# A change to a kernel

A Trainium2 kernel in raw Bass. Each change is traced through the code before it is run; then its result is given, and at the end why.

## The inputs

The reference program's inputs, by name, type and shape:

~~~text
L0_attn_a_x: float32 [1, 2048, 128]
L0_attn_a_Wq: float32 [128, 128]
L0_attn_a_bq: float32 [128]
L0_attn_a_Wk: float32 [128, 128]
L0_attn_a_bk: float32 [128]
L0_attn_a_Wv: float32 [128, 128]
L0_attn_a_bv: float32 [128]
L0_attn_a_Wp: float32 [128, 128]
L0_attn_a_bp: float32 [128]
L0_attn_b_W_qkv: float32 [128, 384]
L0_attn_b_b_qkv: float32 [384]
L0_attn_b_W_out: float32 [128, 128]
L0_attn_b_b_out: float32 [128]
L0_ffn_W_r: float32 [128, 128]
L0_ffn_W_k: float32 [128, 128]
L0_ffn_W_v: float32 [128, 128]
L0_ffn_mu_r: float32 [128]
L0_ffn_mu_k: float32 [128]
~~~

## The kernel

This version passes the check below. Parts that the changes do not touch are left out, as marked.

~~~python
from contextlib import ExitStack
import numpy as np
import concourse.bass as bass
from concourse import mybir
F32 = mybir.dt.float32
BF16 = mybir.dt.bfloat16
ALU = mybir.AluOpType
ACT = mybir.ActivationFunctionType
AX_X = mybir.AxisListType.X
P = 128
S = 2048
H, HD = 16, 8
TILES = S // P
CHUNK = 512
CHUNKS = S // CHUNK
TPC = CHUNK // P
HG = 4
GROUPS = H // HG
UNITS = GROUPS * CHUNKS
STEPS = TILES
ROWS = HG * TPC
# ... lines 22 to 27 stand in the diff
ITEMS = HG * STEPS + 2
TOTAL_ITEMS = UNITS * ITEMS
TURN_STEP = 3
RING = 4
VW = HD + 1
STRIP = 32
PARTS_Q = (0, 0, 1, 0, 2, 1)
PARTS_K = (0, 1, 0, 2, 0, 1)
MROW = 64
SCALE = float(1.0 / np.sqrt(HD))
EPS = 1e-5
ROPE_BASE = 10000.0
(BQ, BK, BQ_SWAP, BK_SWAP, MU_R, MU_K, BV, BP, B_OUT, B_QKV) = range(10)
N_COLS = 6
N_ROWS = 12
def build(nc, x_in, wq, bq, wk, bk, wv, bv, wp, bp, w_qkv, b_qkv, w_out, b_out,
          w_r, w_k, w_v, mu_r, mu_k, cos_t, sin_t, zero_rows, out):
    with ExitStack() as ctx:
        def sb(name, shape, dt):
            return ctx.enter_context(nc.sbuf_tensor(name, shape, dt))
        def sem(name):
            return ctx.enter_context(nc.semaphore(name))
        psum = ctx.enter_context(nc.psum_tensor("psum", [P, 8, CHUNK], F32))
        x = sb("x", [P, TILES, P], F32)
        xnT = sb("xnT", [P, 1 + S], F32)
        attn = sb("attn", [P, TILES, P], F32)
        xn = attn
        kst = sb("kst", [P, 2 * HG * S], BF16)
        qst = sb("qst", [P, 2, HG, CHUNKS, CHUNK], BF16)
        qflat = qst[:].rearrange("p a j c t -> p (a j c t)")
        probs = sb("probs", [P, RING, HG * CHUNK], F32)
        v_all = sb("v_all", [P, GROUPS * TILES * HG * VW], F32)
        v_unit = sb("v_unit", [P, TILES, HG, STRIP], F32)
        o_unit = sb("o_unit", [P, CHUNK], F32)
        parts = [sb("k_parts", [P, 3, S], BF16), sb("q_parts", [P, 3, S], BF16)]
        def in_probs(slot, half):
            return probs[:, slot, half * 2 * CHUNK:(half + 1) * 2 * CHUNK].rearrange("p (b t) -> p b t", b=2)
        cos = probs[:, 0, :]
        sin = probs[:, 1, :]
        comb = in_probs(2, 0)
# ... lines 68 to 74 stand in the diff
        act2 = in_probs(2, 0)
        qkv = kst[:].bitcast(F32)[:, 0:TILES * 3 * P].rearrange("p (n e) -> p n e", n=TILES)
        prod = probs
        hs = qflat.bitcast(F32)[:, 0:TILES * H * H].rearrange("p (n e) -> p n e", n=TILES)
        he = qflat.bitcast(F32)[:, TILES * H * H:2 * TILES * H * H].rearrange("p (n e) -> p n e", n=TILES)
        ctx_raw = parts[0][:].rearrange("p s t -> p (s t)").bitcast(F32)[:, 0:TPC * P].rearrange(
# ... lines 81 to 83 left out
        hrden = sb("hrden", [P, TPC * H], F32)
        wa = sb("wa", [P, 4, P], F32)
        wsw = sb("wsw", [P, 2, P], F32)
        wqkv = sb("wqkv", [P, 3 * P], F32)
# ... lines 88 to 93 stand in the diff
        bcast = sb("bcast", [P, 3, P], F32)
        ident = sb("ident", [P, P], F32)
        ident_b = sb("ident_b", [P, P], BF16)
        ones_row = sb("ones_row", [1, P], F32)
# ... lines 98 to 101 left out
        stats = sb("stats", [P, TILES, 6], F32)
        mv = sb("mv", [P, TILES, 2], F32)
        veps = sb("veps", [P, TILES], F32)
        std = sb("std", [P, TILES], F32)
        rstd = sb("rstd", [P, TILES], F32)
        mpart = sb("mpart", [P, ROWS * KC], F32)
        nmax = sb("nmax", [P, ROWS], F32)
        nmax_r = sb("nmax_r", [P, 2, ROWS], F32)
        nmax_p = sb("nmax_p", [P, ROWS, 3], BF16)
        o_tok = sb("o_tok", [P, TPC * HG, VW], F32)
# ... lines 112 to 124 stand in the diff
        weights_done = sem("weights_done")
        vectors_done = sem("vectors_done")
        dve_step = sem("dve_step")
        var_ready = sem("var_ready")
# ... lines 129 to 131 left out
        turned_copied = sem("turned_copied")
        proj_ready = sem("proj_ready")
        comb_ready = sem("comb_ready")
        hi_ready = sem("hi_ready")
        resid_ready = sem("resid_ready")
        mid_ready = sem("mid_ready")
        lo_ready = sem("lo_ready")
# ... lines 139 to 141 left out
        stack_loading = sem("stack_loading")
        stacks_ready = sem("stacks_ready")
# ... lines 144 to 162 left out
        ctx_ready = sem("ctx_ready")
        xb_ready = sem("xb_ready")
        op_ready = sem("op_ready")
        bias_step = sem("bias_step")
# ... lines 167 to 172 stand in the diff
        act_ready = sem("act_ready")
        kv_ready = sem("kv_ready")
        stored = sem("stored")
        MSTEPS = 6
        def turn_bank(c):
            return psum[:, c % 2, :]
        def proj_bank(n):
            return psum[:, 2 + n % 2, :]
# ... lines 181 to 205 left out
        def max_item(unit, half):
            if isinstance(unit, int) and unit == 0:
                return half
            return unit * ITEMS + (2 + HG * MAX_STEPS[half] + HG - 1 + half - ITEMS)
        def slot(unit, t, j):
            return item(0 if has_next_unit(unit) else UNITS - 1, t, j) % SLOTS
        def sm_banks(kc):
            return psum[:, SLOTS + 2 * kc:SLOTS + 2 + 2 * kc, :].rearrange("p b t -> p (b t)")
        acc = psum[:, 7, :]
        def max_rows(bank):
            return psum[MROW:MROW + 3, bank, :].bitcast(BF16)
        def max_slot(unit, half):
            first = isinstance(unit, int) and unit == 0
            return (half if first else item(0, MAX_STEPS[half], HG - 1) - 1) % SLOTS
        def turned_slot(last):
            return ((TOTAL_ITEMS if last else item(0, TURN_STEP, HG - 1)) + 1) % SLOTS
        def k_cols(unit, j, first, n):
# ... lines 223 to 230 stand in the diff
                body(unit, True, True, True)
            body(UNITS - 2, True, False, True)
            body(UNITS - 1, False, False, True)
        block = ctx.enter_context(nc.Block())
        @block.sync
# ... lines 236 to 242 stand in the diff
            sp.dma_start(wout[:], w_out).then_inc(w_loaded, 16)
            for i, w in enumerate((w_r, w_k, w_v)):
                sp.dma_start(wf_in[:, i, :], w).then_inc(w_loaded, 16)
            sp.dma_start(cos, cos_t).then_inc(trig_loaded, 16)
            sp.dma_start(sin, sin_t).then_inc(trig_loaded, 16)
            for n in range(2 * CHUNKS):
                c, kq = n // 2, n % 2
                sp.wait_ge(lo_ready, n + 1)
                cs = slice(c * CHUNK, (c + 1) * CHUNK)
# ... lines 252 to 275 stand in the diff
                sp.dma_start(dst, x[:, c * TPC:(c + 1) * TPC, :]).then_inc(stored, 16)
            sp.wait_ge(stored, 16 * CHUNKS)
        @block.gpsimd
        def _(pool):
            def row(slot, src):
                pool.dma_start(rows[0:1, slot, :], src).then_inc(rows_loaded, 16)
            for slot, v in ((BQ, bq), (BK, bk), (BV, bv), (BP, bp), (B_OUT, b_out), (MU_R, mu_r), (MU_K, mu_k)):
                row(slot, v.rearrange("(a d) -> a d", a=1))
            pool.dma_start(rows[0:1, B_QKV:N_ROWS, :].rearrange("p k d -> p (k d)"),
                           b_qkv.rearrange("(a d) -> a d", a=1)).then_inc(rows_loaded, 16)
            pool.memset(ident[:], 0.0).then_inc(pool_step, 1)
            pool.memset(ones_row[:], 1.0).then_inc(pool_step, 1)
            pool.wait_ge(pool_step, 2)
            pool.affine_select(out=ident[:], in_=ident[:], compare_op=ALU.not_equal, fill=1.0, base=0,
# ... lines 290 to 306 stand in the diff
                    pool.tensor_copy(
                        v_unit[:, first:first + n, :, 0:VW],
                        v_all[:, bass.ds((unit // CHUNKS) * (TILES * HG * VW) + first * HG * VW, n * HG * VW)
                              ].rearrange("p (t j e) -> p t j e", t=n, j=HG)).then_inc(v_unit_ready, 1)
# ... lines 311 to 314 left out
            pool.tensor_tensor(bias_left[:, 0, :], b_row, bias_row[:, 0, :], ALU.subtract).then_inc(bias_step, 1)
# ... lines 316 to 318 left out
            pool.tensor_tensor(bias_left[:, 1, :], bias_left[:, 0, :], bias_row[:, 1, :],
                               ALU.subtract).then_inc(bias_step, 1)
# ... lines 321 to 325 left out
            pool.tensor_tensor(x[:], x[:], bcast[:, 2, :].unsqueeze(1).to_broadcast([P, TILES, P]),
                               ALU.add).then_inc(xb_ready, 1)
        @block.scalar
        def _(act):
            act.sem_inc(ring_taken, SLOTS)
            def weights():
                act.wait_ge(w_loaded, 9 * 16)
                for i in range(2):
                    pair = wa[:, i, :].rearrange("p (n two) -> p n two", two=2)
                    swap = wsw[:, i, :].rearrange("p (n two) -> p n two", two=2)
                    act.copy(swap[:, :, 0], pair[:, :, 1])
# ... lines 337 to 345 stand in the diff
                act.wait_ge(turned, n + 1)
                act.copy(xnT[:, 1 + c * CHUNK:1 + (c + 1) * CHUNK], turn_bank(c)).then_inc(turned_copied, 1)
            def split():
                for n in range(2 * CHUNKS + 1):
                    if n < 2 * CHUNKS:
                        c, kq = n // 2, n % 2
                        act.wait_ge(comb_ready, n + 1)
                        act.copy(parts[kq][:, 0, c * CHUNK:(c + 1) * CHUNK], comb[:, n % 2, :]).then_inc(hi_ready, 1)
                    if n >= 1:
                        c, kq = (n - 1) // 2, (n - 1) % 2
                        act.wait_ge(resid_ready, n)
                        act.copy(parts[kq][:, 1, c * CHUNK:(c + 1) * CHUNK],
                                 resid[:, (n - 1) % 2, :]).then_inc(mid_ready, 1)
            def copy_max(unit, half):
                act.wait_ge(ring_ready, max_item(unit, half) + 1)
                act.copy(qst[MROW:MROW + 3, bass.ds((unit // CHUNKS) % 2, 1), 2 * half:2 * half + 2,
                             bass.ds(unit % CHUNKS, 1), :],
                         max_rows(max_slot(unit, half)).rearrange("p (a j c t) -> p a j c t", a=1, j=2, c=1)
                         ).then_inc(ring_taken, 1)
            def copy_acc(unit):
                act.wait_ge(pv_done, unit * STEPS + (STEPS + RING))
# ... lines 367 to 372 left out
            def unit_body(unit, has_next, has_second, has_before):
                for t in range(STEPS):
                    for j in range(HG):
# ... lines 376 to 380 left out
                        if j == 0:
                            act.wait_ge(pv_done, unit * STEPS + (t + 1))
                        act.activation(probs[:, t % RING, j * CHUNK:(j + 1) * CHUNK], psum[:, slot(unit, t, j), :],
                                       ACT.Exp, scale=SCALE).then_inc(ring_taken, 1)
# ... lines 385 to 389 left out
            def ffn(f):
                for c in range(CHUNKS):
                    n = CHUNKS * f + c
                    act.wait_ge(rk_ready, n + 1)
                    if c >= 2:
                        act.wait_ge(x_new, CHUNKS * (2 * f + 1) + c - 1)
                        act.wait_ge(kv_ready, n - 1)
                    act.activation(gate[:, c % 2, :], proj_bank(c), ACT.Sigmoid).then_inc(gate_ready, 1)
# ... lines 398 to 400 left out
            def head_attention():
                def exps(c):
                    act.wait_ge(hs_ready, c + 1)
                    act.activation(he[:, c * TPC:(c + 1) * TPC, :], hs[:, c * TPC:(c + 1) * TPC, :],
                                   ACT.Exp, scale=SCALE).then_inc(he_ready, 1)
                for c in range(CHUNKS):
                    for n in range(TPC * c, TPC * (c + 1)):
                        act.wait_ge(qkv_ready, n + 1)
                        act.copy(qkv[:, n, :], qkv_bank(n)).then_inc(qkv_copied, 1)
                    if c >= 1:
# ... lines 411 to 418 stand in the diff
            copy_acc(UNITS - 1)
            copy_turned_output(UNITS - 1, True)
            finish_attention(CHUNKS)
# ... lines 422 to 429 left out
        def _(dve):
            steps = [0]
            def step(ins):
                steps[0] += 1
                ins.then_inc(dve_step, 1)
# ... lines 435 to 466 stand in the diff
                for n in range(TILES):
                    last = dve.tensor_scalar(xn[:, n, :], x[:, n, :], mv[:, n, 0:1], rstd[:, n:n + 1],
                                             ALU.subtract, ALU.mult)
                    if n % TPC == TPC - 1:
                        last.then_inc(xn_ready, 1)
            def projections():
                col = (BK, BQ)
                def combine(n):
                    c, kq = n // 2, n % 2
                    cs = slice(c * CHUNK, (c + 1) * CHUNK)
                    dve.wait_ge(proj_ready, n + 1)
                    bias = cols[:, col[kq]:col[kq] + 1]
                    if n >= 1:
                        dve.wait_ge(comb_ready, n)
                    dve.scalar_tensor_tensor(out=rope1, in0=proj_bank(n), scalar=bias, in1=cos[:, cs],
                                             op0=ALU.add, op1=ALU.mult)
                    done = step(dve.scalar_tensor_tensor(
                        out=rope2, in0=swap_bank(n), scalar=cols[:, col[kq] + 2:col[kq] + 3],
                        in1=sin[:, cs], op0=ALU.add, op1=ALU.mult))
                    dve.wait_ge(dve_step, done)
                    if n >= 2:
# ... lines 488 to 515 stand in the diff
                        for i in range(TPC):
                            last = dve.tensor_tensor(
                                v_dst[:, TPC * c + i, :, :, 0:HD],
                                out_bank(c)[:, i * P:(i + 1) * P].rearrange("p (g j d) -> p g j d", g=GROUPS, j=HG),
                                bcast[:, 0, :].rearrange("p (g j d) -> p g j d", g=GROUPS, j=HG), ALU.add)
                        last.then_inc(v_used, 1)
            def take_max(unit, r, kc):
                dve.wait_ge(sm_ready, unit * ROWS * KC + (KC * r + kc + 1))
                if r == 0 and kc == 0 and not (isinstance(unit, int) and unit == 0):
                    dve.wait_ge(max_step, unit * MSTEPS - (MSTEPS - 1))
                dve.tensor_reduce(mpart[:, KC * r + kc:KC * r + kc + 1], sm_banks(kc), AX_X,
                                  ALU.max).then_inc(sm_free, 1)
            def max_parts(unit, i):
                def wait_step(k):
                    dve.wait_ge(max_step, unit * MSTEPS + k)
                if i == 0:
                    dve.wait_ge(sm_free, unit * ROWS * KC + (ROWS * KC + 2))
                    dve.tensor_reduce(nmax[:], mpart[:].rearrange("p (r k) -> p r k", k=KC), AX_X, ALU.max,
# ... lines 534 to 537 left out
                if i == 2:
                    wait_step(2)
                    dve.tensor_tensor(nmax_r[:, 0, :], nmax[:], nmax_p[:, :, 0], ALU.subtract).then_inc(max_step, 1)
# ... lines 541 to 543 left out
                if i == 4:
                    wait_step(4)
                    dve.tensor_tensor(nmax_r[:, 1, :], nmax_r[:, 0, :], nmax_p[:, :, 1],
                                      ALU.subtract).then_inc(max_step, 1)
# ... lines 548 to 550 left out
            def norm_recip(unit):
                dve.wait_ge(o_taken, unit + 1)
                dve.reciprocal(rden[:].unsqueeze(2), o_tok[:, :, HD:VW]).then_inc(rden_ready, 1)
            def norm_mul(unit):
                dve.wait_ge(rden_ready, unit + 1)
                dve.tensor_tensor(
                    attn[:, bass.ds((unit % CHUNKS) * TPC, TPC), bass.ds((unit // CHUNKS) * (HG * HD), HG * HD)
                         ].rearrange("p q (j d) -> p q j d", j=HG),
                    o_tok[:, :, 0:HD].rearrange("p (q j) d -> p q j d", q=TPC),
                    rden[:].rearrange("p (q j e) -> p q j e", q=TPC, e=1).to_broadcast([P, TPC, HG, HD]),
# ... lines 561 to 570 stand in the diff
                        if has_before and t == TURN_STEP + 1 and kc == 1:
                            norm_mul(unit - 1)
                        k = (t - (STEPS - LEAD)) * KC + kc + 1
# ... lines 574 to 586 stand in the diff
                norm_recip(UNITS - 1)
                norm_mul(UNITS - 1)
            def head_attention():
                head = qkv.rearrange("p n (h e) -> p n h e", h=H)
                done = {}
# ... lines 592 to 596 left out
                def products(i, kind, n):
# ... lines 598 to 600 left out
                    if kind == "qk":
                        dve.wait_ge(qkv_copied, n + 1)
                        shape = [P, HD, H, H]
                        in0 = head[:, n, :, 0:HD].rearrange("p h d -> p d h").unsqueeze(3).to_broadcast(shape)
# ... lines 605 to 613 left out
                    dve.tensor_tensor(dst, in0, in1, ALU.mult).then_inc(prod_ready, 1)
                def sums(i, kind, n):
# ... lines 616 to 618 left out
                    dve.tensor_reduce(ctx_raw[:, n % TPC, :], prod[:, i % RING, :].rearrange("p (g s) -> p s g", g=H),
                                      AX_X, ALU.add).then_inc(dve_summed, 1)
                def shift(i, c):
# ... lines 622 to 624 left out
                    dve.wait_ge(dve_step, got)
                    dve.tensor_tensor(hs[:, c * TPC:(c + 1) * TPC, :].rearrange("p n (h g) -> p (n h) g", h=H), sc,
                                      hmax[:].unsqueeze(2).to_broadcast([P, TPC * H, H]),
                                      ALU.subtract).then_inc(hs_ready, 1)
                def denominators(c):
# ... lines 630 to 634 left out
                    dve.wait_ge(dve_step, got)
                    done[c] = step(dve.reciprocal(hrden[:], hden[:]))
                def divide(i, c):
                    mine = TPC - dve_tiles(c)
                    dve.wait_ge(dve_step, done[c])
                    for raw, a, b, last in ((out_bank(c), 0, mine, i - dve_tiles(c)),
                                            (ctx_raw.rearrange("p n d -> p (n d)"), mine, TPC, i)):
                        wait_summed(last)
# ... lines 643 to 662 left out
            def output_projection(a):
                dve.wait_ge(xb_ready, a + 1)
                for c in range(CHUNKS):
# ... lines 666 to 684 stand in the diff
                    dve.wait_ge(kv_ready, CHUNKS * a + c + 1)
                    dve.wait_ge(gate_ready, CHUNKS * a + c + 1)
                    done = step(dve.tensor_tensor(gate[:, c % 2, :], out_bank(c), gate[:, c % 2, :], ALU.mult))
                    dve.wait_ge(dve_step, done)
                    xc = x[:, c * TPC:(c + 1) * TPC, :].rearrange("p n d -> p (n d)")
                    dve.tensor_tensor(xc, gate[:, c % 2, :], xc, ALU.add).then_inc(x_new, 1)
                for c in range(CHUNKS + 1):
                    if c < CHUNKS:
# ... lines 693 to 698 stand in the diff
            attention()
            output_projection(0)
            layer_norm(1)
# ... lines 702 to 708 left out
        def _(pe):
            pe.sem_inc(pv_done, RING)
            pe.wait_ge(ident_ready, 1)
            def setup():
                pe.wait_ge(w_loaded, 9 * 16)
                for i in range(3):
                    last = pe.transpose(out_bank(1)[:, i * P:(i + 1) * P], wf_in[:, i, :], ident[:])
                last.then_inc(weights_turned, 1)
                pe.wait_ge(rows_done, 1)
                for i in range(N_COLS):
                    pe.matmul(out_bank(0)[:, i:i + 1], rows[0:1, i, :], ones_row[0:1, 0:1], start=True, stop=True)
                for i in range(3):
                    last = pe.matmul(swap_bank(1)[:, i * P:(i + 1) * P], ones_row[:], rows[0:1, N_COLS + i, :],
                                     start=True, stop=True)
                last.then_inc(vectors_spread, 1)
            def turn(tile_of, n, c):
                if c >= 2:
                    pe.wait_ge(turned_copied, n - 1)
                for i in range(TPC):
                    last = pe.transpose(turn_bank(c)[:, i * P:(i + 1) * P], tile_of(TPC * c + i), ident[:])
                last.then_inc(turned, 1)
            def layer_norm(layer):
                for c in range(CHUNKS):
                    pe.wait_ge(xn_ready, CHUNKS * layer + c + 1)
                    turn(lambda i: xn[:, i, :], CHUNKS * (layer + (layer + 1) // 2) + c, c)
            def projections():
                w = (wa[:, 1, :], wa[:, 0, :])
                w_v = wa[:, 2, :]
                pe.wait_ge(weights_done, 1)
                pe.wait_ge(vectors_done, 1)
                for c in range(CHUNKS):
                    pe.wait_ge(turned_copied, c + 1)
                    xc = xnT[:, 1 + c * CHUNK:1 + (c + 1) * CHUNK]
                    for kq in range(2):
                        n = 2 * c + kq
                        if n >= 2:
                            pe.wait_ge(comb_ready, n - 1)
# ... lines 746 to 750 left out
                    for i in range(TPC):
                        last = pe.matmul(out_bank(c)[:, i * P:(i + 1) * P], xc[:, i * P:(i + 1) * P], w_v,
                                         start=True, stop=True)
                    last.then_inc(v_ready, 1)
            def max_scores(unit, r, kc):
                j, qt = r // TPC, r % TPC
                pe.wait_ge(sm_free, unit * ROWS * KC + (KC * r + kc + 1))
                for i in range(KW // CHUNK):
                    last = pe.matmul(sm_banks(kc)[:, i * CHUNK:(i + 1) * CHUNK], q_cols(unit, j, qt * P, P),
                                     k_cols(unit, j, kc * KW + i * CHUNK, CHUNK), start=True, stop=True)
                last.then_inc(sm_ready, 1)
# ... lines 762 to 765 left out
            def product_v(unit, t):
# ... lines 767 to 770 left out
                pe.wait_ge(ring_taken, item(unit, t, HG - 1) + (1 + SLOTS))
                for j in range(HG):
                    last = pe.matmul(acc[STRIP * j:STRIP * (j + 1), :], v_unit[:, t, j, :],
                                     probs[:, t % RING, j * CHUNK:(j + 1) * CHUNK],
                                     start=(t == 0), stop=(t == STEPS - 1))
                last.then_inc(pv_done, 1)
            def turn_output(unit, last_unit):
                pe.wait_ge(o_copied, unit + 1)
                pe.wait_ge(ring_taken, TOTAL_ITEMS - 1 + SLOTS if last_unit
                           else item(unit + 1, TURN_STEP, HG - 1) + (SLOTS - 1))
                for q in range(TPC):
                    last = pe.transpose(psum[:, turned_slot(last_unit), q * P:(q + 1) * P],
                                        o_unit[:, q * P:(q + 1) * P], ident[:])
                last.then_inc(o_turned, 1)
            def turn_max(unit, half):
                if half == 0:
                    pe.wait_ge(max_step, unit * MSTEPS + MSTEPS)
                pe.wait_ge(ring_taken, max_item(unit, half) + 1)
                for i in range(ROWS // 2):
                    last = pe.transpose(max_rows(max_slot(unit, half))[:, i * P:(i + 1) * P],
                                        nmax_p[:, half * (ROWS // 2) + i, :], ident_b[:])
# ... lines 792 to 809 stand in the diff
                    if t >= LAG:
                        if t == LAG and has_before:
                            pe.wait_ge(o_copied, unit)
# ... lines 813 to 831 stand in the diff
                for t in range(STEPS - LAG, STEPS):
                    product_v(UNITS - 1, t)
                turn_output(UNITS - 1, True)
            def head_qkv(n):
                if n < 2:
                    pe.wait_ge(turned_copied, 4 * CHUNKS)
                else:
                    pe.wait_ge(qkv_copied, n - 1)
                first = 1 + n * P
                pe.matmul(qkv_bank(n), xnT[:, first:first + P], wqkv[:], start=True, stop=False)
                pe.matmul(qkv_bank(n), ones_b[:], bias_parts[:], start=False, stop=True).then_inc(qkv_ready, 1)
            def head_attention():
                for n in range(TPC):
                    head_qkv(n)
                for i, (kind, n) in enumerate(items):
                    if kind == "qk" and n + TPC < TILES:
# ... lines 848 to 861 left out
                    for k in range(terms):
                        last = pe.matmul(dst, ident[:], prod[:, i % RING, k * w:(k + 1) * w],
                                         start=(k == 0), stop=(k == terms - 1))
                    last.then_inc(pe_summed, 1)
            def output_projection(a):
# ... lines 867 to 872 left out
                for c in range(CHUNKS):
                    pe.wait_ge(turned_copied, CHUNKS * (3 * a + 1) + c + 1)
                    if c >= 2:
                        pe.wait_ge(x_new, CHUNKS * 2 * a + c - 1)
                    for i in range(TPC):
                        first = 1 + (TPC * c + i) * P
                        last = pe.matmul(out_bank(c)[:, i * P:(i + 1) * P], xnT[:, first:first + P],
                                         (wa[:, 3, :], wout[:])[a], start=True, stop=True)
# ... lines 881 to 892 stand in the diff
                    pe.wait_ge(act_ready, CHUNKS * a + c + 1)
                    if c >= 2:
                        pe.wait_ge(x_new, CHUNKS * (2 * a + 1) + c - 1)
                    for i in range(TPC):
# ... lines 897 to 909 stand in the diff
            layer_norm(1)
            ffn(0)
            layer_norm(2)
# ... lines 913 to 917 left out
def rope_tables():
    inv_freq = (np.float32(1.0) / np.float32(ROPE_BASE) ** (np.arange(0, HD, 2, dtype=np.float32) / np.float32(HD)))
    freqs = np.arange(S, dtype=np.float32)[:, None] * inv_freq.astype(np.float32)
    cos = np.repeat(np.cos(freqs), 2, axis=-1).T
    sin = np.repeat(np.sin(freqs), 2, axis=-1).T
    sign = np.where(np.arange(HD) % 2 == 0, np.float32(-1.0), np.float32(1.0))[:, None]
# ... lines 924 to 946 left out
~~~

## The check

Each version is built for the chip and then run in the instruction-level simulator with its race detector on. The run must end, and the outputs must be finite and agree with the reference within bounds. A version can fail by a data race, a semaphore race, a deadlock, NaN or inf, wrong values, a read of memory that it has not written, or a refusal by the build. The simulator fills memory that was never written with NaN and refuses most reads of bytes that still belong to an earlier tile.

## Change 1, to the kernel above

~~~diff
--- before.py
+++ after.py
@@ -22,6 +22,7 @@
 KC = 2
 KW = S // KC
 LEAD = 4
+FIRST_LEAD = 2
 LAG = 2
 SLOTS = 3
 MAX_STEPS = (STEPS - 3, STEPS - 2)
@@ -68,7 +69,6 @@
         rope1 = in_probs(2, 1)[:, 0, :]
         rope2 = in_probs(2, 1)[:, 1, :]
         resid = in_probs(3, 0)
-        ffn_r = in_probs(0, 0)
         ffn_k = in_probs(0, 1)
         gate = in_probs(1, 0)
         relu = in_probs(1, 1)
@@ -88,6 +88,7 @@
         wout = sb("wout", [P, P], F32)
         wf_in = sb("wf_in", [P, 3, P], F32)
         wfT = sb("wfT", [P, 3, P], F32)
+        wr_mu = sb("wr_mu", [P, 2, P], F32)
         rows = sb("rows", [1, N_ROWS, P], F32)
         cols = sb("cols", [P, N_COLS], F32)
         omu = sb("omu", [P, 2], F32)
@@ -112,13 +113,14 @@
         rden = sb("rden", [P, TPC * HG], F32)
         scratch = [nc.dram_tensor("k_scratch", (3, P, S), BF16, kind="Internal").ap(),
                    nc.dram_tensor("q_scratch", (3, P, S), BF16, kind="Internal").ap()]
-        x_loaded = sem("x_loaded")
+        x_loaded = [sem(f"x_loaded_{c}") for c in range(CHUNKS)]
         w_loaded = sem("w_loaded")
         rows_loaded = sem("rows_loaded")
         trig_loaded = sem("trig_loaded")
         pool_step = sem("pool_step")
         ident_ready = sem("ident_ready")
         zeroed = sem("zeroed")
+        v_unit_cleared = sem("v_unit_cleared")
         rows_done = sem("rows_done")
         weights_turned = sem("weights_turned")
         vectors_spread = sem("vectors_spread")
@@ -167,6 +169,7 @@
         parts_spread = sem("parts_spread")
         x_new = sem("x_new")
         mixed = sem("mixed")
+        wr_mixed = sem("wr_mixed")
         rk_ready = sem("rk_ready")
         gate_ready = sem("gate_ready")
         relu_ready = sem("relu_ready")
@@ -223,8 +226,14 @@
             return kst[:, bass.ds(((unit // CHUNKS) % 2) * (HG * S) + (j * S + first), n)]
         def q_cols(unit, j, first, n):
             return qflat[:, bass.ds(((unit // CHUNKS) % 2) * (HG * S) + (unit % CHUNKS) * CHUNK + (j * S + first), n)]
-        def max_row(unit, t):
-            return (unit + 1, t + LEAD) if t < STEPS - LEAD else (unit + 2, t + LEAD - STEPS)
+        def max_work(unit, t, has_next, has_second, has_before):
+            ahead = STEPS - LEAD
+            if t >= ahead:
+                return [(unit + 2, t - ahead)] if has_second else []
+            if not has_before:
+                rest = ROWS - FIRST_LEAD
+                return [(unit + 1, FIRST_LEAD + k) for k in range(t * rest // ahead, (t + 1) * rest // ahead)]
+            return [(unit + 1, t + LEAD)] if has_next else []
         def attention_units(eng, body):
             body(0, True, True, False)
             with eng.Fori(1, UNITS - 2) as unit:
@@ -236,7 +245,7 @@
         def _(sp):
             for c in range(CHUNKS):
                 src = x_in[c * CHUNK:(c + 1) * CHUNK, :].rearrange("(n p) d -> p n d", p=P)
-                sp.dma_start(x[:, c * TPC:(c + 1) * TPC, :], src).then_inc(x_loaded, 16)
+                sp.dma_start(x[:, c * TPC:(c + 1) * TPC, :], src).then_inc(x_loaded[c], 16)
             for i, w in enumerate((wq, wk, wv, wp)):
                 sp.dma_start(wa[:, i, :], w).then_inc(w_loaded, 16)
             sp.dma_start(wqkv[:], w_qkv).then_inc(w_loaded, 16)
@@ -252,24 +261,29 @@
                 sp.dma_start(scratch[kq][:, :, cs].rearrange("s p t -> p s t"),
                              parts[kq][:, :, cs]).then_inc(scratch_written, 16)
             sp.wait_ge(scratch_written, 2 * CHUNKS * 16)
-            sp.wait_ge(zeroed, 1)
+            kdst = kst[:].rearrange("p (a j t) -> p a j t", a=2, j=HG)
+            qdst = qst[:].rearrange("p a j c t -> p a j (c t)")
+            loads = 0
             for g in range(GROUPS):
                 half = g % 2
-                if g >= 2:
+                if g < 2:
+                    sp.wait_ge(zeroed, g + 1)
+                else:
                     sp.wait_ge(ring_taken, SLOTS + item((g - 1) * CHUNKS, 0, 0))
-                heads = slice(g * HG * HD, (g + 1) * HG * HD)
-                kdst = kst[:].rearrange("p (a j t) -> p a j t", a=2, j=HG)
-                for slot in range(len(PARTS_K)):
-                    at = slice(HD * slot, HD * slot + HD)
-                    sp.dma_start(kdst[at, half], scratch[0][PARTS_K[slot], heads, :].rearrange(
-                        "(j d) t -> d j t", j=HG)).then_inc(stack_loading, 16)
-                    sp.dma_start(qst[at, half].rearrange("p j c t -> p j (c t)"),
-                                 scratch[1][PARTS_Q[slot], heads, :].rearrange(
-                                     "(j d) t -> d j t", j=HG)).then_inc(stack_loading, 16)
                 sp.dma_start(qst[MROW:MROW + 3, half].rearrange("p j c t -> p (j c t)").bitcast(F32),
                              zero_rows).then_inc(stack_loading, 16)
-                sp.wait_ge(stack_loading, 13 * 16 * (g + 1))
-                sp.sem_inc(stacks_ready, 1)
+                loads += 1
+                for first, last in ((0, 1), (1, HG)) if g == 0 else ((0, HG),):
+                    heads = slice((g * HG + first) * HD, (g * HG + last) * HD)
+                    for slot_row in range(len(PARTS_K)):
+                        at = slice(HD * slot_row, HD * slot_row + HD)
+                        sp.dma_start(kdst[at, half, first:last], scratch[0][PARTS_K[slot_row], heads, :].rearrange(
+                            "(j d) t -> d j t", d=HD)).then_inc(stack_loading, 16)
+                        sp.dma_start(qdst[at, half, first:last], scratch[1][PARTS_Q[slot_row], heads, :].rearrange(
+                            "(j d) t -> d j t", d=HD)).then_inc(stack_loading, 16)
+                        loads += 2
+                    sp.wait_ge(stack_loading, 16 * loads)
+                    sp.sem_inc(stacks_ready, 1)
             for c in range(CHUNKS):
                 sp.wait_ge(x_new, 3 * CHUNKS + c + 1)
                 dst = out[c * CHUNK:(c + 1) * CHUNK, :].rearrange("(n p) d -> p n d", p=P)
@@ -290,17 +304,40 @@
                                pattern=[[-1, P]], channel_multiplier=1).then_inc(pool_step, 1)
             pool.wait_ge(pool_step, 3)
             pool.tensor_copy(ident_b[:], ident[:]).then_inc(ident_ready, 1)
-            pool.memset(kst[:].bitcast(F32), 0.0).then_inc(pool_step, 1)
-            pool.memset(qflat.bitcast(F32), 0.0).then_inc(pool_step, 1)
-            pool.memset(v_unit[:], 0.0).then_inc(pool_step, 1)
-            pool.wait_ge(pool_step, 6)
-            pool.memset(kst[MROW:MROW + 3, :], 1.0).then_inc(zeroed, 1)
-            pool.wait_ge(zeroed, 1)
+            def clear_stacks(half):
+                cs = slice(half * HG * S // 2, (half + 1) * HG * S // 2)
+                pool.memset(kst[:].bitcast(F32)[:, cs], 0.0).then_inc(pool_step, 1)
+                pool.memset(qflat.bitcast(F32)[:, cs], 0.0).then_inc(pool_step, 1)
+                pool.wait_ge(pool_step, 3 + 2 * (half + 1))
+                pool.memset(kst[MROW:MROW + 3, half * HG * S:(half + 1) * HG * S], 1.0).then_inc(zeroed, 1)
+                pool.wait_ge(zeroed, half + 1)
+            def residual(n):
+                c, kq = n // 2, n % 2
+                pool.wait_ge(comb_ready, n + 1)
+                pool.wait_ge(hi_ready, n + 1)
+                if n >= 2:
+                    pool.wait_ge(lo_ready, n - 1)
+                    pool.wait_ge(mid_ready, n - 1)
+                pool.tensor_tensor(resid[:, n % 2, :], comb[:, n % 2, :],
+                                   parts[kq][:, 0, c * CHUNK:(c + 1) * CHUNK], ALU.subtract).then_inc(resid_ready, 1)
+            def low(n):
+                c, kq = n // 2, n % 2
+                pool.wait_ge(mid_ready, n + 1)
+                pool.tensor_tensor(parts[kq][:, 2, c * CHUNK:(c + 1) * CHUNK], resid[:, n % 2, :],
+                                   parts[kq][:, 1, c * CHUNK:(c + 1) * CHUNK], ALU.subtract).then_inc(lo_ready, 1)
+            clear_stacks(0)
+            for n in range(2 * CHUNKS + 1):
+                if n < 2 * CHUNKS:
+                    residual(n)
+                if n >= 1:
+                    low(n - 1)
+            clear_stacks(1)
             pool.wait_ge(vectors_done, 1)
             pool.wait_ge(xn_ready, CHUNKS)
             pool.tensor_tensor(x[:], x[:], bcast[:, 1, :].unsqueeze(1).to_broadcast([P, TILES, P]),
                                ALU.add).then_inc(xb_ready, 1)
             pool.wait_ge(v_used, CHUNKS)
+            pool.wait_ge(v_unit_cleared, 1)
             with pool.Fori(0, UNITS) as unit:
                 for first, n in ((0, TILES - LAG), (TILES - LAG, LAG)):
                     pool.wait_ge(pv_done, unit * STEPS + (RING + first + n - STEPS))
@@ -337,9 +374,16 @@
                     act.copy(swap[:, :, 1], pair[:, :, 0])
                 act.wait_ge(weights_turned, 1)
                 act.copy(wfT[:].rearrange("p k n -> p (k n)"), out_bank(1)[:, 0:3 * P]).then_inc(weights_done, 1)
+            def mixed_weights():
+                act.wait_ge(vectors_done, 1)
+                act.wait_ge(weights_done, 1)
+                act.activation(wr_mu[:, 0, :], wfT[:, 0, :], ACT.Copy, scale=cols[:, MU_R:MU_R + 1])
+                act.activation(wr_mu[:, 1, :], wfT[:, 0, :], ACT.Copy, scale=omu[:, 0:1]).then_inc(wr_mixed, 1)
             def layer_norm(layer):
                 act.wait_ge(var_ready, layer + 1)
                 act.activation(std[:], veps[:], ACT.Sqrt).then_inc(std_ready, 1)
+                if layer == 0:
+                    weights()
                 for c in range(CHUNKS):
                     copy_turned(CHUNKS * (layer + (layer + 1) // 2) + c, c)
             def copy_turned(n, c):
@@ -411,8 +455,8 @@
                         exps(c - 1)
                 exps(CHUNKS - 1)
             layer_norm(0)
-            weights()
             split()
+            mixed_weights()
             copy_max(0, 0)
             copy_max(0, 1)
             attention_units(act, unit_body)
@@ -435,32 +479,41 @@
                 return steps[0]
             dve.sem_inc(sm_free, 2)
             dve.sem_inc(o_done, 1)
+            dve.memset(v_unit[:], 0.0).then_inc(v_unit_cleared, 1)
             dve.memset(xnT[:, 0:1], 0.0)
             step(dve.memset(v_all[:].rearrange("p (n e) -> p n e", e=VW)[:, :, HD:VW], 1.0))
-            def vectors():
+            def swap_rows():
                 dve.wait_ge(rows_loaded, 8 * 16)
                 pair = rows[0:1, BQ:BK + 1, :].rearrange("p k (n two) -> p k n two", two=2)
                 swap = rows[0:1, BQ_SWAP:BK_SWAP + 1, :].rearrange("p k (n two) -> p k n two", two=2)
                 dve.tensor_copy(swap[:, :, :, 0], pair[:, :, :, 1])
                 dve.tensor_copy(swap[:, :, :, 1], pair[:, :, :, 0]).then_inc(rows_done, 1)
+            def vectors():
                 dve.wait_ge(vectors_spread, 1)
                 dve.tensor_copy(bcast[:].rearrange("p k n -> p (k n)"), swap_bank(1)[:, 0:3 * P])
                 done = step(dve.tensor_copy(cols[:], out_bank(0)[:, 0:N_COLS]))
                 dve.wait_ge(dve_step, done)
                 dve.tensor_scalar(omu[:], cols[:, MU_R:MU_K + 1], -1.0, 1.0, ALU.mult, ALU.add).then_inc(vectors_done, 1)
+            stats_step = {}
+            def statistics(layer, c):
+                if c < CHUNKS:
+                    if layer == 0:
+                        dve.wait_ge(x_loaded[c], 16)
+                    else:
+                        dve.wait_ge(x_new, CHUNKS * (layer - 1) + c + 1)
+                    for n in range(TPC * c, TPC * (c + 1)):
+                        stats_step[layer, c] = step(dve.bn_stats(stats[:, n, :], x[:, n, :]))
+                if c >= 1:
+                    dve.wait_ge(dve_step, stats_step[layer, c - 1])
+                    for n in range(TPC * (c - 1), TPC * c):
+                        stats_step[layer] = step(dve.bn_aggr(mv[:, n, :], stats[:, n, :]))
             def layer_norm(layer):
-                for n in range(TILES):
-                    if n % TPC == 0:
-                        if layer == 0:
-                            dve.wait_ge(x_loaded, 16 * CHUNKS)
-                        else:
-                            dve.wait_ge(x_new, CHUNKS * (layer - 1) + n // TPC + 1)
-                    done = step(dve.bn_stats(stats[:, n, :], x[:, n, :]))
-                dve.wait_ge(dve_step, done)
-                for n in range(TILES):
-                    done = step(dve.bn_aggr(mv[:, n, :], stats[:, n, :]))
-                dve.wait_ge(dve_step, done)
+                for c in range(CHUNKS + 1) if layer == 0 else (CHUNKS - 1, CHUNKS):
+                    statistics(layer, c)
+                dve.wait_ge(dve_step, stats_step[layer])
                 dve.tensor_scalar(veps[:], mv[:, :, 1], EPS, None, ALU.add).then_inc(var_ready, 1)
+                if layer == 0:
+                    swap_rows()
                 dve.wait_ge(std_ready, layer + 1)
                 done = step(dve.reciprocal(rstd[:], std[:]))
                 dve.wait_ge(dve_step, done)
@@ -488,28 +541,10 @@
                         dve.wait_ge(resid_ready, n - 1)
                         dve.wait_ge(hi_ready, n - 1)
                     dve.tensor_tensor(comb[:, n % 2, :], rope1, rope2, ALU.add).then_inc(comb_ready, 1)
-                def residual(n):
-                    c, kq = n // 2, n % 2
-                    dve.wait_ge(hi_ready, n + 1)
-                    if n >= 2:
-                        dve.wait_ge(lo_ready, n - 1)
-                        dve.wait_ge(mid_ready, n - 1)
-                    dve.tensor_tensor(resid[:, n % 2, :], comb[:, n % 2, :],
-                                      parts[kq][:, 0, c * CHUNK:(c + 1) * CHUNK], ALU.subtract).then_inc(resid_ready, 1)
-                def low(n):
-                    c, kq = n // 2, n % 2
-                    dve.wait_ge(mid_ready, n + 1)
-                    dve.tensor_tensor(parts[kq][:, 2, c * CHUNK:(c + 1) * CHUNK], resid[:, n % 2, :],
-                                      parts[kq][:, 1, c * CHUNK:(c + 1) * CHUNK], ALU.subtract).then_inc(lo_ready, 1)
                 dve.wait_ge(trig_loaded, 32)
-                for n in range(2 * CHUNKS + 2):
-                    if n < 2 * CHUNKS:
-                        combine(n)
-                    if 1 <= n <= 2 * CHUNKS:
-                        residual(n - 1)
-                    if n >= 2:
-                        low(n - 2)
-                    if n % 2 == 1 and n < 2 * CHUNKS:
+                for n in range(2 * CHUNKS):
+                    combine(n)
+                    if n % 2 == 1:
                         c = n // 2
                         dve.wait_ge(v_ready, c + 1)
                         v_dst = v_all[:].rearrange("p (g t j e) -> p t g j e", g=GROUPS, t=TILES, j=HG)
@@ -561,10 +596,9 @@
                     ALU.mult).then_inc(o_done, 1)
             def unit_body(unit, has_next, has_second, has_before):
                 for t in range(STEPS):
-                    there = has_next if t < STEPS - LEAD else has_second
+                    work = max_work(unit, t, has_next, has_second, has_before)
                     for kc in range(KC):
-                        if there:
-                            v, r = max_row(unit, t)
+                        for v, r in work[:1]:
                             take_max(v, r, kc)
                         if has_before and t == TURN_STEP + 1 and kc == 0:
                             norm_recip(unit - 1)
@@ -574,13 +608,16 @@
                         if has_next and 0 <= k < MSTEPS // 2:
                             max_parts(unit + 1, 2 * k)
                             max_parts(unit + 1, 2 * k + 1)
+                    for v, r in work[1:]:
+                        for kc in range(KC):
+                            take_max(v, r, kc)
             def attention():
                 for r in range(ROWS):
                     for kc in range(KC):
                         take_max(0, r, kc)
                 for i in range(MSTEPS):
                     max_parts(0, i)
-                for r in range(LEAD):
+                for r in range(FIRST_LEAD):
                     for kc in range(KC):
                         take_max(1, r, kc)
                 attention_units(dve, unit_body)
@@ -666,19 +703,17 @@
                     dve.wait_ge(op_ready, CHUNKS * a + c + 1)
                     xc = x[:, c * TPC:(c + 1) * TPC, :].rearrange("p n d -> p (n d)")
                     dve.tensor_tensor(xc, out_bank(c), xc, ALU.add).then_inc(x_new, 1)
+                    if c >= 1:
+                        statistics(2 * a + 1, c - 1)
             def ffn(a):
-                layer = 2 * a + 1
                 def mixes(c):
                     dve.wait_ge(turned_copied, CHUNKS * (3 * a + 2) + c + 1)
                     if c >= 2:
                         dve.wait_ge(rk_ready, CHUNKS * a + c - 1)
                     cur = xnT[:, 1 + c * CHUNK:1 + (c + 1) * CHUNK]
                     prev = xnT[:, c * CHUNK:(c + 1) * CHUNK]
-                    dve.tensor_scalar(ffn_r[:, c % 2, :], cur, cols[:, MU_R:MU_R + 1], None, ALU.mult)
                     done = step(dve.tensor_scalar(ffn_k[:, c % 2, :], cur, cols[:, MU_K:MU_K + 1], None, ALU.mult))
                     dve.wait_ge(dve_step, done)
-                    dve.scalar_tensor_tensor(out=ffn_r[:, c % 2, :], in0=prev, scalar=omu[:, 0:1],
-                                             in1=ffn_r[:, c % 2, :], op0=ALU.mult, op1=ALU.add)
                     dve.scalar_tensor_tensor(out=ffn_k[:, c % 2, :], in0=prev, scalar=omu[:, 1:2],
                                              in1=ffn_k[:, c % 2, :], op0=ALU.mult, op1=ALU.add).then_inc(mixed, 1)
                 def gated(c):
@@ -693,6 +728,8 @@
                         mixes(c)
                     if c >= 1:
                         gated(c - 1)
+                    if c >= 2 and a == 0:
+                        statistics(2, c - 2)
             layer_norm(0)
             vectors()
             projections()
@@ -792,18 +829,17 @@
                 last.then_inc(ring_ready, 1)
             def unit_body(unit, has_next, has_second, has_before):
                 for t in range(STEPS):
-                    there = has_next if t < STEPS - LEAD else has_second
-                    v, r = max_row(unit, t)
+                    work = max_work(unit, t, has_next, has_second, has_before)
                     if t == STEPS - LEAD and has_second:
-                        pe.wait_ge(stacks_ready, (unit + 2) // CHUNKS + 1)
-                    if there:
+                        pe.wait_ge(stacks_ready, (unit + 2) // CHUNKS + 2)
+                    for v, r in work[:1]:
                         max_scores(v, r, 0)
                     if t == TURN_STEP + 1 and has_before:
                         pe.wait_ge(o_taken, unit)
                     scores(unit, t, 0)
                     scores(unit, t, 1)
                     scores(unit, t, 2)
-                    if there:
+                    for v, r in work[:1]:
                         max_scores(v, r, 1)
                     if has_next and t in MAX_STEPS:
                         turn_max(unit + 1, MAX_STEPS.index(t))
@@ -813,19 +849,22 @@
                         product_v(unit, t - LAG)
                     elif has_before:
                         product_v(unit - 1, t + (STEPS - LAG))
+                    for v, r in work[1:]:
+                        max_scores(v, r, 0)
+                        max_scores(v, r, 1)
                     if t == TURN_STEP and has_before:
                         turn_output(unit - 1, False)
                     scores(unit, t, 3)
             def attention():
-                pe.wait_ge(stacks_ready, 1)
                 for r in range(ROWS):
+                    if r in (0, TPC):
+                        pe.wait_ge(stacks_ready, 1 + r // TPC)
                     for kc in range(KC):
                         max_scores(0, r, kc)
-                for r in range(LEAD):
+                for r in range(FIRST_LEAD):
                     for kc in range(KC):
                         max_scores(1, r, kc)
-                    if r == 1:
-                        turn_max(0, 0)
+                turn_max(0, 0)
                 turn_max(0, 1)
                 pe.wait_ge(ring_taken, SLOTS + 2)
                 attention_units(pe, unit_body)
@@ -881,12 +920,15 @@
                     last.then_inc(op_ready, 1)
             def ffn(a):
                 def gates(c):
-                    pe.wait_ge(mixed, CHUNKS * a + c + 1)
+                    pe.wait_ge(turned_copied, CHUNKS * (3 * a + 2) + c + 1)
                     if c >= 2:
                         pe.wait_ge(relu_ready, CHUNKS * a + c - 1)
                     for i in range(TPC):
-                        pe.matmul(proj_bank(c)[:, i * P:(i + 1) * P], ffn_r[:, c % 2, i * P:(i + 1) * P],
-                                  wfT[:, 0, :], start=True, stop=True)
+                        for k in range(2):
+                            first = (TPC * c + i) * P + 1 - k
+                            pe.matmul(proj_bank(c)[:, i * P:(i + 1) * P], xnT[:, first:first + P],
+                                      wr_mu[:, k, :], start=(k == 0), stop=(k == 1))
+                    pe.wait_ge(mixed, CHUNKS * a + c + 1)
                     pe.matmul(swap_bank(c), wfT[:, 1, :], ffn_k[:, c % 2, :], start=True,
                               stop=True).then_inc(rk_ready, 1)
                 def values(c):
@@ -897,13 +939,15 @@
                         last = pe.matmul(out_bank(c)[:, i * P:(i + 1) * P], act2[:, c % 2, i * P:(i + 1) * P],
                                          wfT[:, 2, :], start=True, stop=True)
                     last.then_inc(kv_ready, 1)
+                if a == 0:
+                    pe.wait_ge(wr_mixed, 1)
                 for c in range(CHUNKS + 1):
                     if c < CHUNKS:
                         gates(c)
                     if c >= 1:
                         values(c - 1)
+            setup()
             layer_norm(0)
-            setup()
             projections()
             attention()
             output_projection(0)
~~~

### Trace

1. The diff, in order:
 - New constant `FIRST_LEAD = 2`; `ffn_r` dropped; `wr_mu` [P, 2, P] F32 added (1 KiB per partition).
 - `x_loaded` becomes one semaphore per chunk; `v_unit_cleared` and `wr_mixed` are new.
 - `max_row` is replaced by `max_work`, which returns a list of rows for each step.
 - SP: stack loads per half, group 0 split into head 0 and heads 1 to 3; `stacks_ready` gains one count.
 - Pool: `clear_stacks(half)`, with `residual` and `low` moved from DVE.
 - ACT: `weights()` moves into `layer_norm(0)`; `mixed_weights` is added.
 - DVE: clears `v_unit`; `swap_rows` and `statistics` are split out; `unit_body` loops over `work[:1]` and then `work[1:]`.
 - PE: `setup()` first; `work[1:]` late in the step; `gates` sums two matmuls.

2. Start-up order. PE `setup` needs `w_loaded` at 144 (nine loads of 16) and `rows_done`. DVE gives `rows_done` in `swap_rows`, after `var_ready` and before its wait on `std_ready`. ACT gives `std_ready` first and only then enters `weights()`, which waits for `weights_turned` from PE's transposes, issued before PE waits for `rows_done`. DVE's `vectors()` waits for `vectors_spread`, the end of `setup`. No cycle. PE writes swap and out banks again in `projections`, behind `weights_done` and `vectors_done`.

3. Does Pool's `residual`/`low` pair stall or race? Pool touches only SBUF here, so the Trainium skill's PSUM page, which bars GpSimd from PSUM, is respected. Trip n=0: waits `comb_ready` 1 and `hi_ready` 1. Trip n=2: waits `lo_ready` 1 and `mid_ready` 1, which `low(0)`, issued in trip 1, and ACT's copy give. Trip 8 runs only `low(7)`, waiting `mid_ready` 8. Combine n overwrites `comb[n % 2]` after `resid_ready` n-1 and `hi_ready` n-1, so readers of trip n-2 are finished. SP stores after `lo_ready`, which follows mid and hi. Ordered.

4. Clears. `pool_step` reaches 3, then 5 and 7, matching `3 + 2 * (half + 1)`. The F32 slice is HG*S/2 = 4096 columns, thus 8192 bf16 columns, the same half that the 1.0 memset covers. SP waits for `zeroed` 1 for group 0 and 2 for group 1. Group 0 loads touch half 0 while Pool clears half 1. `v_unit` is zeroed by DVE and Pool waits for `v_unit_cleared` before copying into it. Closed.

5. Stack loads. Group 0 issues 1 zero-row load and 12 for head 0, waits 208, increments `stacks_ready` to 1; 12 more, waits 400, increments to 2. Each batch drains before the next count, so the shared semaphore is not ambiguous. PE waits 1 at r=0 and 2 at r=4 (`TPC`), the first row with j=1. Group g ends at g+2, matching `(unit + 2) // CHUNKS + 2`.

6. What does `max_work` hand out in unit 0, where `has_before` is False? `ahead` = 12 and `rest` = 14. At t=0: k from 0 to 1, row 2. At t=5: 70//12 = 5 to 84//12 = 7, so rows 7 and 8. At t=11: 154//12 = 12 to 168//12 = 14, so rows 14 and 15. All of rows 2 to 15 are covered, and t=12 to 15 give unit 2 rows 0 to 3. PE and DVE take the rows in one order. The coverage is right; the placement of the second row at t=11 needs its own test.

7. DVE at t=11 of unit 0. In the `kc` loop: `for v, r in work[:1]: take_max(v, r, kc)`, then `k = (t - (STEPS - LEAD)) * KC + kc + 1`, then `if has_next and 0 <= k < MSTEPS // 2: max_parts(unit + 1, 2 * k)`. With t=11: kc=0 gives k = -1; kc=1 gives k = 0. So `max_parts(1, 0)` is issued at t=11, kc=1, inside the loop. Row 15 stands in `for v, r in work[1:]`, after that loop.

8. Does `max_parts(1, 0)` need row 15? Its line is `dve.wait_ge(sm_free, unit * ROWS * KC + (ROWS * KC + 2))`: 32 + 34 = 66. `sm_free` starts at 2 through `dve.sem_inc(sm_free, 2)` and rises by one per `take_max`. By this point DVE has taken unit 0's 32 halves and unit 1's rows 0 to 14, 30 halves: 2 + 32 + 30 = 64. The missing two increments come from `take_max(1, 15, 0)` and `take_max(1, 15, 1)`, which the same DVE program issues after this wait. The earlier version took row 15 at t=11 in the kc loop itself, so the count stood at exactly 66 when the wait came.

9. Could another engine supply the two? PE only waits on `sm_free` in `max_scores`; the printed increments are the initial 2 and `take_max`. The Trainium skill's overview says that each engine has its own instruction stream and program counter, so DVE cannot pass its own wait to reach row 15. PE can still compute row 15 into both banks, having waits of 63 and 64, but no reader comes. PE then reaches t=13 (`MAX_STEPS[0]`), where `turn_max(1, 0)` waits for `max_step` at 12, which DVE will never give. The stop is permanent.

10. Do later bodies share this? With `has_before` True the list has one row, so `work[1:]` is empty and t=11 takes row 15 in the kc loop. Only unit 0 stalls, and unit 0 always runs.

11. Remaining places. Unit 0's `turn_max` now follows two rows of unit 1; DVE reads those after all `max_parts(0, i)`, and `take_max(1, 0, 0)` waits `max_step` 1, so that closes. `wr_mu` is written by ACT after `vectors_done` and `weights_done`, and PE waits `wr_mixed` before its first gate. The gate pair accumulates with start at k=0 and stop at k=1 on one 128-column slice before the next slice begins, so an earlier slice's cleared bits are never accumulated on again. `x_loaded[c]` covers exactly its chunk.

12. Weighing: the start-up, Pool and stack changes before unit 0 close by their waits. At step 11 of unit 0 DVE waits for `sm_free` 66 with 64 in hand, and its own later instructions hold the missing counts. This holds on every schedule, so the forecast is a hang.

Verdict before the run: it deadlocks (chance of passing: 3 in 100).

### Result

The version deadlocked.

~~~text
DeadlockException: Deadlock detected!
simulate(): machine quiescent with 44 timeline(s) still parked — deadlock:
  core 0 I-131: parked on SemWait { wait: SyncWait { sync_type: semaphore, id: 136, ant_name: Some("ring_taken"), wait_mode: sem_ge_imm, wait_value: Some(269), wait_reg: None }, receive_overhead_ns: 0 }
  core 0 I-1606: parked on SemWait { wait: SyncWait { sync_type: semaphore, id: 134, ant_name: Some("sm_free"), wait_mode: sem_ge_imm, wait_value: Some(66), wait_reg: None }, receive_overhead_ns: 7 }
  core 0 I-2785: parked on SemWait { wait: SyncWait { sync_type: semaphore, id: 134, ant_name: Some("sm_free"), wait_mode: sem_ge_imm, wait_value: Some(65), wait_reg: None }, receive_overhead_ns: 29 }
[cut]
~~~

## Trying a fix

Step 8 found the fault: DVE's parked `sm_free` 66 is `max_parts(1, 0)` with 64 counted, before row 15 in `work[1:]`. PE's 65 is `max_scores(2, 0, 0)`, and SP's `ring_taken` 269 is its group 2 wait. Row 15 must precede that call; PE's row order stays.

~~~diff
--- before.py
+++ after.py
@@ -605,11 +605,12 @@
                         if has_before and t == TURN_STEP + 1 and kc == 1:
                             norm_mul(unit - 1)
+                        if kc == KC - 1:
+                            for v, r in work[1:]:
+                                for half in range(KC):
+                                    take_max(v, r, half)
                         k = (t - (STEPS - LEAD)) * KC + kc + 1
                         if has_next and 0 <= k < MSTEPS // 2:
                             max_parts(unit + 1, 2 * k)
                             max_parts(unit + 1, 2 * k + 1)
-                    for v, r in work[1:]:
-                        for kc in range(KC):
-                            take_max(v, r, kc)
             def attention():
                 for r in range(ROWS):
~~~

At t=11 of unit 0 DVE now takes row 14, then both halves of row 15, so `sm_free` stands at 66 before `max_parts(1, 0)`. PE issues row 15 without needing `max_step`, and both engines keep one row order. Later bodies have an empty `work[1:]`. The remaining risk is a race or wrong values in parts the deadlock hid, such as the summed gates or early statistics; their printed waits appear sufficient. Chance of passing: 88 in 100.

The patched version passed the check.

The run confirms the order: the whole check passes with `max_parts(1, 0)` behind row 15; nothing was run on a chip. The patch cures the fault. DVE's order changes only at t=11 of unit 0, and `max_parts(1, 0)` gives up only a place ahead of row 15 that it could not use. That the wait for `ring_taken` is SP's rests on `item`, whose definition is left out, so it is likely.

## Why change 1 failed

The deciding rule comes from the code: on one engine, a wait must not need increments that only that engine's later instructions supply. Before the change, DVE took row 15 inside the `kc` loop, ahead of `max_parts(1, 0)`, and program order alone protected the count. The Trainium skill's overview gives each engine its own program counter, so a chip would hang as well (not run).

The trace in hindsight. The forecast was right, by the true cause; steps 6 to 8 decided it. Step 9 is false where it says "PE then reaches t=13": at t=12 `max_work` gives unit 2 row 0, and `max_scores(2, 0, 0)` stops PE one count short, before `turn_max(1, 0)`. Step 9's claim about who increments `sm_free` rested on the printed lines; the parked waits agree with it. Step 10's "the list has one row" is loose: with `has_before` True the list has at most one row, and in the last unit it is empty; the conclusion of the step stands. The deadlocked run settled nothing about the stages after unit 0; the patched version ran through them and passed the check.

To carry over. When a schedule change spreads work unevenly over steps and puts the surplus after a loop, count at each step with a surplus whether a wait that the same engine issues before the surplus already needs it.
